# Routed-expert phase: TensorE steps reordered across tiles, and the per-tile expert tables packed into one base-8 word

A Trainium2 kernel in raw Bass, reviewed for correctness before it was run.

## The reference

~~~python
import numpy as np
import jax
import jax.numpy as jnp
def _softmax(x, axis=-1):
    return jax.nn.softmax(x, axis=axis)
def _gelu(x):
    return jax.nn.gelu(x, approximate=True)
def _silu(x):
    return jax.nn.silu(x)
def _sigmoid(x):
    return jax.nn.sigmoid(x)
def _layernorm(x, axis=-1, eps=1e-05):
    m = jnp.mean(x, axis=axis, keepdims=True)
    v = jnp.var(x, axis=axis, keepdims=True)
    return (x - m) / jnp.sqrt(v + eps)
def _scatter_add(tgt, idx, src, axis=0):
    return tgt.at[idx].add(src)
def _segment_sum(src, seg, n):
    return jax.ops.segment_sum(src, seg, n)
kernel_name = 'mk_prb_d1_jaxref_r4_74f626'
def setup_inputs(seed: int=0):
    np.random.seed(seed)
    _w = jnp.asarray
    def _L0_attn_setup():
        import jax, jax.numpy as jnp
        import numpy as np
        D_MODEL = 256
        N_HEADS = 16
        ORDER = 6
        P2 = 2 * ORDER - 1
        EPS_CLAMP = 1e-06
        EPS_DEN = 1e-07
        def _beta_np():
            j = np.arange(ORDER, dtype=np.float32)
            alpha = (j + 1.0) ** (-1.5)
            tail = np.flip(np.cumsum(np.flip(alpha)))
            beta = np.concatenate([np.zeros(1, np.float32), tail[1:].astype(np.float32), np.zeros(ORDER - 1, np.float32)])
            return beta / beta.sum()
        def _cheb(x):
            T = [jnp.ones_like(x), x]
            for _ in range(2, P2):
                T.append(2.0 * x * T[-1] - T[-2])
            return jnp.stack(T, axis=3)
        key = jax.random.key(seed)
        k1, k2, k3 = jax.random.split(key, 3)
        B, S, D = (2, 256, D_MODEL)
        x = jax.random.normal(k1, (B, S, D), dtype=jnp.float32)
        W_in = jax.random.normal(k2, (3 * D, D), dtype=jnp.float32) * 0.02
        W_out = jax.random.normal(k3, (D, D), dtype=jnp.float32) * 0.02
        return {'x': x, 'W_in': W_in, 'W_out': W_out}
    _L0_attn_in = _L0_attn_setup()
    def _L0_ffn_setup():
        import jax, jax.numpy as jnp
        import numpy as np
        H = 256
        I = 512
        E = 8
        B, S = (2, 1024)
        EPS = 1e-05
        INIT = 0.02
        def _layernorm(x, w, b):
            mu = jnp.mean(x, axis=-1, keepdims=True)
            var = jnp.mean(jnp.square(x - mu), axis=-1, keepdims=True)
            return (x - mu) * jax.lax.rsqrt(var + EPS) * w + b
        key = jax.random.key(seed)
        ks = jax.random.split(key, 9)
        return {'hidden_states': jax.random.normal(ks[0], (B, S, H), jnp.float32), 'ln_w': jnp.ones((H,), jnp.float32), 'ln_b': jnp.zeros((H,), jnp.float32), 'router_w': jax.random.normal(ks[1], (H, E), jnp.float32) * INIT, 'gate_w': jax.random.normal(ks[2], (E, H, I), jnp.float32) * INIT, 'up_w': jax.random.normal(ks[3], (E, H, I), jnp.float32) * INIT, 'down_w': jax.random.normal(ks[4], (E, I, H), jnp.float32) * INIT, 'sh_gate': jax.random.normal(ks[5], (H, I), jnp.float32) * INIT, 'sh_up': jax.random.normal(ks[6], (H, I), jnp.float32) * INIT, 'sh_down': jax.random.normal(ks[7], (I, H), jnp.float32) * INIT}
    _L0_ffn_in = _L0_ffn_setup()
    _d = {'L0_attn_x': _L0_attn_in['x'], 'L0_attn_W_in': _L0_attn_in['W_in'], 'L0_attn_W_out': _L0_attn_in['W_out'], 'L0_ffn_ln_w': _L0_ffn_in['ln_w'], 'L0_ffn_ln_b': _L0_ffn_in['ln_b'], 'L0_ffn_router_w': _L0_ffn_in['router_w'], 'L0_ffn_gate_w': _L0_ffn_in['gate_w'], 'L0_ffn_up_w': _L0_ffn_in['up_w'], 'L0_ffn_down_w': _L0_ffn_in['down_w'], 'L0_ffn_sh_gate': _L0_ffn_in['sh_gate'], 'L0_ffn_sh_up': _L0_ffn_in['sh_up'], 'L0_ffn_sh_down': _L0_ffn_in['sh_down']}
    _x0 = _d['L0_attn_x']
    _d['L0_attn_x'] = jax.random.normal(jax.random.fold_in(jax.random.key(seed), 1), (2, 2048, 256), dtype=_x0.dtype)
    del _x0
    return _d
def reference(L0_attn_x, L0_attn_W_in, L0_attn_W_out, L0_ffn_ln_w, L0_ffn_ln_b, L0_ffn_router_w, L0_ffn_gate_w, L0_ffn_up_w, L0_ffn_down_w, L0_ffn_sh_gate, L0_ffn_sh_up, L0_ffn_sh_down):
    def _L0_attn_ref(x, W_in, W_out):
        import jax, jax.numpy as jnp
        import numpy as np
        D_MODEL = 256
        N_HEADS = 16
        ORDER = 6
        P2 = 2 * ORDER - 1
        EPS_CLAMP = 1e-06
        EPS_DEN = 1e-07
        def _beta_np():
            j = np.arange(ORDER, dtype=np.float32)
            alpha = (j + 1.0) ** (-1.5)
            tail = np.flip(np.cumsum(np.flip(alpha)))
            beta = np.concatenate([np.zeros(1, np.float32), tail[1:].astype(np.float32), np.zeros(ORDER - 1, np.float32)])
            return beta / beta.sum()
        def _cheb(x):
            T = [jnp.ones_like(x), x]
            for _ in range(2, P2):
                T.append(2.0 * x * T[-1] - T[-2])
            return jnp.stack(T, axis=3)
        B, S, D = x.shape
        H, Dh = (N_HEADS, D // N_HEADS)
        qkv = jnp.einsum('bsd,ed->bse', x, W_in)
        q, k, v = jnp.split(qkv, 3, axis=-1)
        q = q.reshape(B, S, H, Dh).transpose(0, 2, 1, 3)
        k = k.reshape(B, S, H, Dh).transpose(0, 2, 1, 3)
        v = v.reshape(B, S, H, Dh).transpose(0, 2, 1, 3)
        inv_sqrt_d = 1.0 / jnp.sqrt(jnp.float32(Dh))
        xq = jnp.clip(q * inv_sqrt_d, -1.0 + EPS_CLAMP, 1.0 - EPS_CLAMP)
        xk = jnp.clip(k * inv_sqrt_d, -1.0 + EPS_CLAMP, 1.0 - EPS_CLAMP)
        Tq = _cheb(xq)
        Tk = _cheb(xk)
        beta = jnp.asarray(_beta_np())
        Tv = Tk * v[:, :, :, None, :]
        kv_prefix = jnp.cumsum(Tv, axis=2)
        ks_prefix = jnp.cumsum(Tk.sum(axis=-1), axis=2)
        kv_beta = kv_prefix * beta[None, None, None, :, None]
        k_beta = ks_prefix * beta[None, None, None, :]
        num = (Tq * kv_beta).sum(axis=3)
        den = (Tq.sum(axis=-1) * k_beta).sum(axis=3)
        out_h = num / (den[..., None] + EPS_DEN)
        out = out_h.transpose(0, 2, 1, 3).reshape(B, S, H * Dh)
        return jnp.einsum('bsd,ed->bse', out, W_out)
    def _L0_ffn_ref(hidden_states, ln_w, ln_b, router_w, gate_w, up_w, down_w, sh_gate, sh_up, sh_down):
        import jax, jax.numpy as jnp
        import numpy as np
        H = 256
        I = 512
        E = 8
        B, S = (2, 1024)
        EPS = 1e-05
        INIT = 0.02
        def _layernorm(x, w, b):
            mu = jnp.mean(x, axis=-1, keepdims=True)
            var = jnp.mean(jnp.square(x - mu), axis=-1, keepdims=True)
            return (x - mu) * jax.lax.rsqrt(var + EPS) * w + b
        b, s, h = hidden_states.shape
        normed = _layernorm(hidden_states, ln_w, ln_b)
        xf = normed.reshape(-1, h)
        logits = xf @ router_w
        top_idx = jnp.argmax(logits, axis=-1)
        top_score = jax.nn.sigmoid(jnp.max(logits, axis=-1))
        def body(acc, ew):
            g, u, d, e = ew
            w = jnp.where(top_idx == e, top_score, 0.0)[:, None]
            xe = xf * w
            hmid = jax.nn.silu(xe @ g) * (xe @ u)
            return (acc + hmid @ d, None)
        routed, _ = jax.lax.scan(body, jnp.zeros_like(xf), (gate_w, up_w, down_w, jnp.arange(E)))
        shared = jax.nn.silu(xf @ sh_gate) * (xf @ sh_up) @ sh_down
        moe_out = (routed + shared).reshape(b, s, h)
        return hidden_states + moe_out
    x = L0_attn_x
    xn = _layernorm(x, axis=-1)
    x = x + _L0_attn_ref(xn, L0_attn_W_in, L0_attn_W_out) + _L0_ffn_ref(xn, L0_ffn_ln_w, L0_ffn_ln_b, L0_ffn_router_w, L0_ffn_gate_w, L0_ffn_up_w, L0_ffn_down_w, L0_ffn_sh_gate, L0_ffn_sh_up, L0_ffn_sh_down)
    return x
_drawn_inputs = setup_inputs
def setup_inputs(seed=0):
    import zlib
    import numpy as np
    out = dict(_drawn_inputs(seed))
    spreads = {'L0_ffn_ln_w': (1.0, 0.6), 'L0_ffn_ln_b': (0.0, 0.8)}
    factors = {'L0_attn_W_in': 8.0,
     'L0_attn_W_out': 8.0,
     'L0_ffn_router_w': 8.0,
     'L0_ffn_gate_w': 8.0,
     'L0_ffn_up_w': 8.0,
     'L0_ffn_down_w': 8.0,
     'L0_ffn_sh_gate': 4.609,
     'L0_ffn_sh_up': 4.52,
     'L0_ffn_sh_down': 4.546}
    for name, (base, spread) in spreads.items():
        noise = np.random.default_rng([zlib.crc32(name.encode()), seed]).standard_normal(out[name].shape)
        drawn = base * np.exp(spread * noise) if base else spread * noise
        out[name] = jnp.asarray(drawn.astype(out[name].dtype))
    for name, factor in factors.items():
        out[name] = (out[name] * factor).astype(out[name].dtype)
    return out
~~~

## The kernel before

This version passed the check below.

Parts that the change does not touch are left out, as marked.

~~~python
from contextlib import ExitStack
import numpy as np
import concourse.bass as bass
from concourse import mybir
ALU = mybir.AluOpType
ACT = mybir.ActivationFunctionType
AX = mybir.AxisListType.X
F32 = mybir.dt.float32
F32R = mybir.dt.float32r
I32 = mybir.dt.int32
P = 128
B, S, D = 2, 2048, 256
N = B * S
NT = N // P
BLK = 512
TPB = BLK // P
NB = N // BLK
UNIT = BLK // 2
TPU = UNIT // P
NC = D // P
HEADS = 16
DH = D // HEADS
I = 512
NI = I // P
E = 8
LN_EPS = 1e-5
M = 5
R = M * HEADS
HG = DH // NC
ST = NT + E - 1
PAIRS = (ST - 3) // 2
SLOTS = 2
WCOLS = 2 * NC * I + NI * D
# ... lines 34 to 40 left out
BETA = chebyshev_weights()
SCALE = 16.0 / BETA[0]
A2, A3 = 4 * BETA[1] * SCALE, BETA[2] * SCALE
A4, A5 = 64 * BETA[3] * SCALE, 16 * BETA[4] * SCALE
DEN_EPS = 1e-7 * SCALE
CLIP = float(np.float32(1.0 - 1e-6)) * 4.0
# ... lines 47 to 52 left out
CONST, SENT_COLS = layout(
    ("ident", P), ("before", P), ("upto", P), ("ksum", M * R), ("qsum", M * R), ("tileno", E * ST))
SET, CONST_COLS = layout(
# ... lines 56 to 58 left out
def constants():
# ... lines 60 to 82 left out
    put("tileno", np.broadcast_to(np.arange(ST, dtype=np.float32)[None, None], (P, E, ST)))
    return c
def token_layer_kernel(nc, consts, x, W_in, W_out, ln_w, ln_b, router_w, gate_w, up_w, down_w,
                       sh_gate, sh_up, sh_down, out):
    with ExitStack() as ctx:
        def sb(name, shape, dt=F32):
            return ctx.enter_context(nc.sbuf_tensor(name, shape, dt))
        def bank(name):
            return ctx.enter_context(nc.psum_tensor(name, [P, BLK], F32))
        def sem(name):
            return ctx.enter_context(nc.semaphore(name))
        x_rows = x.rearrange("b s d -> (b s) d")
        out_rows = out.rearrange("b s d -> (b s) d")
        expert_rows = nc.dram_tensor("expert_rows", [N + 1, D], F32, kind="Internal").ap()
        rest_rows = nc.dram_tensor("rest_rows", [N + 1, D], F32, kind="Internal").ap()
        table = nc.dram_tensor("table", [ST * P, 2], I32, kind="Internal").ap()
        def tiles_of(dram):
            return dram[0:N, :].rearrange("(t p) d -> p t d", p=P)
        cst = sb("cst", [P, CONST_COLS])
        def const(name, part=P):
            a, b = CONST[name]
            return cst[0:part, a:b]
        ident = const("ident")
        router = sb("router", [P, NC, E])
        ln_scale = sb("ln_scale", [P, NC])
        ln_shift = sb("ln_shift", [P, NC])
        rounded = sb("rounded", [P, 2 * SLOTS * WCOLS + 4 * D + 2 * I], F32R)
        rounded_at = [0]
        def view(width):
            rounded_at[0] += width
            return rounded[:, rounded_at[0] - width:rounded_at[0]]
        win_hi, win_lo = [view(3 * NC * D).rearrange("p (k s d) -> p k s d", k=NC, s=3) for _ in range(2)]
        xnT_hi, xnT_lo, xfT_hi, xfT_lo = [view(NC * BLK).rearrange("p (c n) -> p c n", c=NC) for _ in range(4)]
        gu_hi, gu_lo = [view(2 * NC * I) for _ in range(2)]
        rounded_at[0] = 2 * SLOTS * WCOLS
        e_xT_hi, e_xT_lo = [[view(D) for _ in range(2)] for _ in range(2)]
        e_hT_hi, e_hT_lo = [view(I) for _ in range(2)]
        down_s = sb("down_s", [P, NI, D])
        wout = sb("wout", [P, NC, D])
        experts = sb("experts", [P, SLOTS * WCOLS])
        work = sb("work", [P, 16, BLK])
        terms = sb("terms", [P, M, NC, UNIT + 1])
# ... lines 125 to 128 left out
        xT_raw = sb("xT_raw", [P, NC, BLK])
        hid = sb("hid", [P, NI, BLK])
        silu = sb("silu", [P, BLK])
        ksb, qsb, acc, prod = [sb(n, [P, TPU * R]) for n in ("ksb", "qsb", "acc", "prod")]
        den = sb("den", [P, TPU * HEADS])
        recip = sb("recip", [P, TPU * HEADS])
        recip_wide = sb("recip_wide", [P, TPU * HEADS, HG])
        NS = 5
        stats = sb("stats", [P, (NB + 1) * TPB * NS])
        stats_now = sb("stats_now", [P, 2 * TPB * NS])
        logit = sb("logit", [P, E, NT])
        expert_ends = sb("expert_ends", [P, E])
        place = sb("place", [P, NT], I32)
        place_now = sb("place_now", [P, TPB], I32)
        entry = sb("entry", [P, NT * 2], I32)
        entry_now = sb("entry_now", [P, TPB * 2], I32)
        sorted_entry = sb("sorted_entry", [P, ST * 2], I32)
        seat_x, seat_r, seat_o = [sb(n, [P, 2], I32) for n in ("seat_x", "seat_r", "seat_o")]
        tile_needs = sb("tile_needs", [1, ST], I32)
        tile_at = sb("tile_at", [1, ST], I32)
        tile_other = sb("tile_other", [1, ST], I32)
        tile_split = sb("tile_split", [1, ST], I32)
        def flat(ap):
            return ap.rearrange("p a b -> p (a b)")
        def pair(ap):
            return ap.rearrange("p (c n) -> p c n", c=NC)
        W = {name: work[:, n, :] for n, name in enumerate(
            ("kraw", "qraw", "uk", "yk", "sk", "rk", "uq", "yq3", "yq2", "sq", "rq", "uy", "ur", "t1", "t2", "t3"))}
        FS = {name: fsum[:, n, :] for n, name in enumerate(
            ("uk", "yk", "sk", "uyk", "urk", "uq", "yq3", "sq", "uyq", "urq"))}
        x_all = flat(work[:, :, :]).rearrange("p (t d) -> p t d", d=D)
        flat_run, flat_fsum = run[:, :, :, :].rearrange("p m c n -> p (m c n)"), flat(fsum[:, :, :])
        ring = [t[:, h * TPB * D:(h + 1) * TPB * D].rearrange("p (t d) -> p t d", d=D) for t in (flat_run, flat_fsum) for h in range(2)]
        logT = hid[0:E, 2, :]
        ring_T = (base, rest)
        raw_gate = experts[:, 0:NC * I]
        raw_up = experts[:, NC * I:2 * NC * I]
        raw_in = experts[:, 2048:2048 + 6 * D].rearrange("p (s c d) -> p s c d", s=3, c=NC)
        raw_out = experts[:, 3584:3584 + 2 * D].rearrange("p (r d) -> p r d", r=2)
        raw_out_c = experts[:, 4096:4096 + 2 * D].rearrange("p (r d) -> p r d", r=2)
        grids = experts[:, 4608:4608 + 6 * E * NT].rearrange("p (k n) -> p k n", k=6)
        moments6 = silu[:, 0:NT * 6].rearrange("p (t s) -> p t s", s=6)
        moments = silu[:, NT * 6:NT * 8].rearrange("p (t s) -> p t s", s=2)
# ... lines 172 to 182 left out
        PIECES = 3
        PIECE = WCOLS // PIECES
# ... lines 185 to 228 left out
        FIRSTS = 16 * (2 + 2 * NC)
        CONSTS = 16 * 2
        INS = 16 * (3 * NC + 1)
        RAWS = 16 * 3
        GROUPS, GB = 2, 4
        def steady(eng):
            eng.sem_inc(passed, 1)
        def piece(slot, n, part=None):
            if part is None:
                return experts[:, bass.ds(slot * WCOLS + n * PIECE, PIECE)]
            return rounded[:, bass.ds(slot * (2 * WCOLS) + (part * WCOLS + n * PIECE), PIECE)]
        def split_hi(act, slot, n):
            act.activation(piece(slot, n, 0), piece(slot, n), ACT.Copy).then_inc(w_high, 1)
        def split_lo(eng, slot, n):
            eng.tensor_tensor(piece(slot, n, 1), piece(slot, n), piece(slot, n, 0).bitcast(F32), ALU.subtract).then_inc(w_low, 1)
        block = ctx.enter_context(nc.Block())
        @block.sync
        def _(sp):
# ... lines 247 to 260 left out
            def load_block(into, b, done):
                sp.dma_start(into[:, :, :], tiles_of(x_rows)[:, bass.ds(b * TPB, TPB), :]).then_inc(done, 16)
            load_block(x_next, 0, x_next_in)
            tileno_at = slice(*CONST["tileno"])
# ... lines 265 to 277 left out
            def load_expert(e):
# ... lines 279 to 281 left out
                sp.dma_start(up.rearrange("p (c n) -> p c n", c=NC), up_w[e].rearrange("(c p) n -> p c n", p=P)).then_inc(w_landed[e], 16)
                sp.dma_start(down.rearrange("p (i n) -> p i n", i=NI), down_w[e].rearrange("(i p) n -> p i n", p=P)).then_inc(w_landed[e], 16)
            def tell_loaded(e):
                sp.wait_ge(w_landed[e], 48)
# ... lines 286 to 293 left out
            def body(b, first, last):
                if not first:
                    sp.wait_ge(rest_done, 2 * b)
                    sp.dma_start(tiles_of(rest_rows)[:, bass.ds((b - 1) * TPB, TPB), :], rest[:, :, :]).then_inc(rest_stored, 16)
                if not last:
                    sp.wait_ge(base_ready, b + 1)
# ... lines 300 to 310 left out
            for e in range(SLOTS, E):
                sp.wait_ge(w_low, PIECES * (e - SLOTS + 1))
                load_expert(e)
                tell_loaded(e)
            sp.wait_ge(rest_stored, 16 * NB)
        @block.gpsimd
        def _(pool):
# ... lines 318 to 350 left out
            POOL_STEPS = 4
# ... lines 352 to 381 left out
            def low_xf(b):
                for k in range(NC):
                    low(b, k, NC + k, xfT_lo, xfT_hi, xfT_lo_ready)
            def copy_stats(b, first=False):
                if not first:
                    pool.wait_ge(base_ready, b)
                pool.tensor_copy(stats_now[:, :], stats[:, bass.ds(b * (TPB * NS), 2 * TPB * NS)]).then_inc(now_copied, 1)
            def store_entries(b):
                pool.wait_ge(entries_stored, 16 * TPB * b)
                steady(pool)
                pool.tensor_copy(place_now[:, :], place[:, bass.ds(b * TPB, TPB)])
                pool.tensor_copy(entry_now[:, :], entry[:, bass.ds(b * TPB * 2, TPB * 2)]).then_inc(entry_copied, 1)
                pool.wait_ge(entry_copied, b + 1)
                steady(pool)
                for j in range(TPB):
                    pool.indirect_dma_start(
                        out=table, out_offset=bass.IndirectOffsetOnAxis(ap=place_now[:, j:j + 1], axis=0),
                        in_=entry_now[:, 2 * j:2 * j + 2], in_offset=None).then_inc(entries_stored, 16)
            def body(b, first, last):
                if not first:
# ... lines 402 to 441 left out
            def seat(into, set_, t, h):
                pool.tensor_copy(into[:, h:h + 1], sorted_entry[:, bass.ds(2 * t, 1)]).then_inc(set_, 1)
            def gather_row(t, i, h):
                seat(seat_x, seat_x_set, t, h)
                pool.wait_ge(seat_x_set, t + 1)
                steady(pool)
                pool.indirect_dma_start(out=e_rows[h], out_offset=None, in_=expert_rows,
                                        in_offset=bass.IndirectOffsetOnAxis(ap=seat_x[:, h:h + 1], axis=0)).then_inc(row_in[h], 16)
            def gather_rest(t, i, h):
                seat(seat_r, seat_r_set, t, h)
                pool.wait_ge(seat_r_set, t + 1)
                steady(pool)
                pool.indirect_dma_start(out=e_rest[h], out_offset=None, in_=rest_rows,
                                        in_offset=bass.IndirectOffsetOnAxis(ap=seat_r[:, h:h + 1], axis=0)).then_inc(rest_in[h], 16)
            def tile(t, i, h, rows_ahead=True, rest_ahead=True):
                if rows_ahead:
                    pool.wait_ge(xT_ps, t + 2)
# ... lines 459 to 467 left out
                pool.indirect_dma_start(out=out_rows, out_offset=bass.IndirectOffsetOnAxis(ap=seat_o[:, h:h + 1], axis=0),
                                        in_=e_y[h], in_offset=None, bounds_check=N - 1, oob_is_err=False).then_inc(out_stored[h], 16)
                if rest_ahead:
                    pool.wait_ge(rest_in[h], 16 * i + 16)
# ... lines 472 to 486 left out
            tile(ST - 1, PAIRS + 1, 0, False, False)
            pool.wait_ge(out_stored[0], 16 * (PAIRS + 2))
            pool.wait_ge(out_stored[1], 16 * (PAIRS + 1))
        @block.scalar
        def _(act):
# ... lines 492 to 654 left out
            act.activation(entry[:, :].bitcast(F32).rearrange("p (t c) -> p t c", c=2)[:, :, 1:2], best.unsqueeze(2),
                           ACT.Sigmoid).then_inc(score_ready, 1)
            body(0, True, False)
            with act.Fori(1, NB - 1) as b:
                body(b, False, False)
            body(NB - 1, False, True)
            widen(2 * NB - 1)
            act.wait_ge(u_ps, NI * NB)
            act.wait_ge(w_loaded, 2)
            for n in range(PIECES):
                split_hi(act, 1, n)
            act.wait_ge(quot_ready, 2 * NB)
            act.wait_ge(entries_back, 16)
            score = sorted_entry[:, :].bitcast(F32)
            def keep_xT(t, i, h):
                act.wait_ge(xT_ps, t + 1)
                act.wait_ge(xT_lo_ready, t)
                steady(act)
                for c in range(NC):
                    ins = affine(e_xT[:, c * P:(c + 1) * P], pT[:, c * P:(c + 1) * P], c)
                ins.then_inc(xT_kept, 1)
                act.wait_ge(xT_kept, t + 1)
                act.wait_ge(eu_ps[h], i)
                steady(act)
                act.activation(e_xT_hi[h], e_xT, ACT.Copy).then_inc(xT_hi_ready, 1)
            def expert_gate(t, h):
                act.wait_ge(eg_ps, t + 1)
                act.wait_ge(ehid_ready, t)
                act.activation(e_silu, e_gate[h][:, :], ACT.Silu, scale=score[:, bass.ds(2 * t + 1, 1)]).then_inc(esilu_ready, 1)
            def keep_hT(t):
                act.wait_ge(hT_ps, t + 1)
                act.wait_ge(y_ps, t)
                steady(act)
                act.activation(e_hT_hi, pQ[:, :], ACT.Copy).then_inc(hT_hi_ready, 1)
            def tile(t, i, h, ahead=True):
                e = act.value_load(tile_split[0:1, bass.ds(t, 1)], min_val=0, max_val=E - 1)
                other = act.value_load(tile_other[0:1, bass.ds(t, 1)], min_val=0, max_val=SLOTS - 1)
                with act.If(e > 0):
                    act.wait_ge(w_loaded, e + 1)
                    act.wait_ge(eu_ps[1 - h], i + h)
                    steady(act)
                    split_hi(act, other, 0)
                expert_gate(t, h)
                keep_hT(t - 1)
                if ahead:
                    keep_xT(t + 1, i + h, 1 - h)
                with act.If(e > 0):
                    split_hi(act, other, 1)
                    act.wait_ge(y_ps, t)
                    steady(act)
                    split_hi(act, other, 2)
            keep_xT(0, 0, 0)
            expert_gate(0, 0)
            keep_xT(1, 0, 1)
            with act.Fori(0, PAIRS) as i:
                tile(2 * i + 1, i, 1)
                tile(2 * i + 2, i + 1, 0)
            tile(ST - 2, PAIRS, 1)
            tile(ST - 1, PAIRS + 1, 0, False)
            keep_hT(ST - 1)
        @block.vector
        def _(dve):
            steps = [0]
            def stat_op(ins):
                steps[0] += 1
                ins.then_inc(stat_step, 1)
                dve.wait_ge(stat_step, steps[0])
            for g in range(GROUPS):
                at = slice(g * GB * TPB, (g + 1) * GB * TPB)
# ... lines 724 to 734 left out
                both_rstd = stat[:, at, 0:3:2].rearrange("p t k -> p k t")
                stat_op(dve.tensor_scalar(v[:, 0, :], var, LN_EPS, None, ALU.add))
                dve.scalar_tensor_tensor(v[:, 1, :], v[:, 0, :], LN_EPS, v[:, 0, :], ALU.mult, ALU.add).then_inc(var_ready, 1)
                dve.wait_ge(var_ready, g + 1)
# ... lines 739 to 754 left out
                for k, s in ((1, 0), (3, 2)):
                    dve.scalar_tensor_tensor(stat[:, at, k], mean, -1.0, stat[:, at, s], ALU.mult, ALU.mult)
                dve.tensor_scalar(stat[:, at, 4], stat[:, at, 0], 1.0, None, ALU.add).then_inc(stats_ready, 1)
            dve.wait_ge(in_loaded, INS)
            for r in range(2):
                ins = dve.tensor_copy(raw_out_c[:, r, :].rearrange("p (c h g) -> p c h g", c=NC, g=HG),
                                      raw_out[:, r, :].rearrange("p (h c g) -> p c h g", c=NC, g=HG))
            ins.then_inc(out_sorted, 1)
            rsteps = [0]
            def route_op(ins):
                rsteps[0] += 1
                ins.then_inc(route_step, 1)
                dve.wait_ge(route_step, rsteps[0])
            def by_tile(ap):
                return ap.rearrange("p e t -> p t e")
            equal, ranked, onehot, upto, where, sums = (grids[:, k, :].rearrange("p (e t) -> p e t", e=E) for k in range(6))
            first = hid[:, 1, 64:64 + NT]
            seats_f = hid[:, 1, 96:96 + NT]
            tiles_i = hid[:, 1, 128:128 + E].bitcast(I32)
            tiles_f, starts = (hid[:, 1, 136 + 8 * k:144 + 8 * k] for k in range(2))
            ends = expert_ends[:, :]
            past = grids[0:1, 0:2, :].rearrange("p a b -> p (a b)")[:, 0:E * ST].rearrange("p (e t) -> p e t", e=E)
            expert, wrap, column = (grids[0:1, 3, 64 * k:64 * k + ST] for k in range(3))
            dve.wait_ge(logit_ready, NB)
            dve.wait_ge(const_loaded, CONSTS)
            dve.wait_ge(const_set, 4)
            dve.tensor_reduce(best, by_tile(logit[:, :, :]), AX, ALU.max).then_inc(best_ready, 1)
            dve.wait_ge(best_ready, 1)
            route_op(dve.tensor_tensor(equal, logit[:, :, :], best[:, None, :].to_broadcast([P, E, NT]), ALU.is_equal))
            route_op(dve.tensor_tensor(ranked, equal, rank, ALU.mult))
            route_op(dve.tensor_reduce(first, by_tile(ranked), AX, ALU.max))
            dve.tensor_tensor(onehot, ranked, first[:, None, :].to_broadcast([P, E, NT]), ALU.is_equal).then_inc(onehot_ready, 1)
            for s in range(3):
                dve.wait_ge(whi_ready, s + 1)
                dve.tensor_tensor(win_lo[:, :, s, :], pair((pK, pV, pQ)[s][:, :]), win_hi[:, :, s, :].bitcast(F32),
                                  ALU.subtract).then_inc(wlo_ready, 1)
            dve.wait_ge(before_ps, 1)
            flat_upto, flat_sums = upto.rearrange("p e t -> p (e t)"), sums.rearrange("p e t -> p (e t)")
            route_op(dve.tensor_tensor_scan(flat_upto, flat(tilemask), pR[:, 0:E * NT], 0.0, ALU.mult, ALU.add))
            route_op(dve.tensor_tensor(flat_sums, flat_upto, pR[:, 0:E * NT], ALU.subtract))
            route_op(dve.tensor_tensor(where.rearrange("p e t -> p (e t)"), flat_sums, pS[:, 0:E * NT], ALU.add))
            route_op(dve.tensor_scalar(tiles_i, upto[:, :, NT - 1], float(P - 1), None, ALU.add))
            route_op(dve.tensor_scalar(tiles_i, tiles_i, P.bit_length() - 1, None, ALU.arith_shift_right))
            route_op(dve.tensor_scalar(tiles_f, tiles_i, 1.0, None, ALU.max))
            route_op(dve.tensor_tensor_scan(ends, tiles_f, tiles_f, 0.0, ALU.add, ALU.bypass))
            route_op(dve.tensor_tensor(starts, ends, tiles_f, ALU.subtract))
            route_op(dve.tensor_scalar(starts, starts, float(P), None, ALU.mult))
            route_op(dve.tensor_tensor(sums, where, starts.unsqueeze(2).to_broadcast([P, E, NT]), ALU.add))
            route_op(dve.tensor_tensor(where, sums, onehot, ALU.mult))
            route_op(dve.tensor_reduce(seats_f, by_tile(where), AX, ALU.add))
            dve.tensor_copy(place[:, :], seats_f).then_inc(place_ready, 1)
            DEN_STEPS = 5
# ... lines 807 to 814 left out
            def denominator(u, b, keep):
# ... lines 816 to 822 left out
                if keep:
                    dve.tensor_scalar(acc[:, 0:R], acc[:, 0:R], KEEP(b), None, ALU.mult).then_inc(acc_kept, 1)
                dve.wait_ge(recip_ready, u)
                dve.tensor_reduce(den[:, :], prod[:, :].rearrange("p (j m h) -> p j h m", j=TPU, m=M), AX,
                                  ALU.add).then_inc(den_step, 1)
                dve.wait_ge(den_step, DEN_STEPS * u + 4)
                dve.tensor_scalar(den[:, :], den[:, :], DEN_EPS, None, ALU.add).then_inc(den_step, 1)
                dve.wait_ge(den_step, DEN_STEPS * u + 5)
                dve.wait_ge(wide_ready, u)
# ... lines 832 to 836 left out
            def KEEP(b):
                at = CONST["keep"][0] + 1
                return cst[:, bass.ds(b + at, 1)]
            def hidden(b, n):
                dve.wait_ge(silu_ready, NI * b + n + 1)
# ... lines 842 to 852 left out
            UNIT_STEPS = 19
            def unit(b, a, first):
                u = 2 * b + a
                count[0] = 0
                def step(ins):
                    ins.then_inc(dve_step, 1)
                    count[0] += 1
# ... lines 860 to 888 left out
                if a == 1:
                    denominator(u - 1, b, False)
                elif not first:
                    denominator(u - 1, b - 1, True)
                dve.wait_ge(rk_ready, u + 1)
                g4 = dve.scalar_tensor_tensor(term(3), sk, -0.125, v, ALU.add, ALU.mult).then_inc(v_used, 1)
                g5 = step(dve.scalar_tensor_tensor(term(4), rk, -5.0 / 64, term(0), ALU.add, ALU.mult))
                if a == 1:
                    hidden(b, 1)
# ... lines 898 to 906 left out
                need(r3)
                p3 = step(dve.scalar_tensor_tensor(t1, yq3, -0.75 * A3, sum_(2), ALU.add, ALU.mult))
                dve.wait_ge(rq_ready, u + 1)
                need(r5)
                p5 = step(dve.scalar_tensor_tensor(t2, rq, -5.0 / 64 * A5, sum_(4), ALU.add, ALU.mult))
                p2 = step(dve.scalar_tensor_tensor(t3, yq2, -0.5 * A2, sum_(1), ALU.add, ALU.mult))
                need(p5)
                a1 = step(dve.tensor_tensor(t1, t1, t2, ALU.add))
                if a == 0 and not first:
                    add_rest(b - 1)
                if a == 1:
                    hidden(b, 2)
                need(a1)
                p4 = step(dve.scalar_tensor_tensor(t2, sq, -0.125 * A4, sum_(3), ALU.add, ALU.mult))
                a2 = step(dve.tensor_tensor(t1, t1, sum_(0), ALU.add))
                need(p4)
                a3 = step(dve.tensor_tensor(t3, t3, t2, ALU.add))
                need(a2)
                a4 = step(dve.tensor_tensor(t1, t1, uq, ALU.mult))
                if a == 0:
                    sums_of_k(u, b, first)
                else:
                    hidden(b, 3)
                need(a4)
                dve.wait_ge(out_ps, 2 * b)
                numer = step(dve.tensor_tensor(num[:, a], t1, t3, ALU.add))
                if a == 0:
                    step(dve.tensor_copy(terms[:, :, :, 0:1], run[:, :, :, UNIT:UNIT + 1]))
                else:
                    step(dve.tensor_scalar(terms[:, :, :, 0:1], run[:, :, :, UNIT:UNIT + 1], KEEP(b), None, ALU.mult))
                if a == 0:
                    hidden(b, 0)
                else:
                    sums_of_k(u, b, True)
                assert count[0] == UNIT_STEPS, count[0]
            dve.wait_ge(zero_set, 3)
            dve.wait_ge(pads_stored, 80)
            for r in range(GB):
                dve.wait_ge(normed_stored[r], 16 * GROUPS)
            unit(0, 0, True)
            route_op(dve.tensor_tensor(past, const("tileno", 1).rearrange("p (e t) -> p e t", e=E),
                                       ends[0:1, :].unsqueeze(2).to_broadcast([1, E, ST]), ALU.is_ge))
            route_op(dve.tensor_reduce(expert, by_tile(past), AX, ALU.add))
            route_op(dve.tensor_scalar(expert, expert, float(E - 1), None, ALU.min))
            route_op(dve.tensor_copy(column, expert))
            for k in range(SLOTS, E, SLOTS):
                route_op(dve.tensor_scalar(wrap, expert, float(k), -float(SLOTS), ALU.is_ge, ALU.mult))
                route_op(dve.tensor_tensor(column, column, wrap, ALU.add))
            dve.tensor_scalar(tile_at[:, :], column, float(2 * WCOLS), None, ALU.mult)
            dve.tensor_scalar(tile_other[:, :], column, -1.0, 1.0, ALU.mult, ALU.add)
            dve.tensor_scalar(tile_needs[:, :], expert, float(PIECES), float(PIECES), ALU.mult, ALU.add)
            begins, follower = wrap, column
            route_op(dve.memset(begins[:, 0:1], 0.0))
            route_op(dve.tensor_tensor(begins[:, 1:ST], expert[:, 1:ST], expert[:, 0:ST - 1], ALU.subtract))
            route_op(dve.tensor_scalar(follower, expert, 1.0, None, ALU.add))
            route_op(dve.tensor_tensor(follower, follower, begins, ALU.mult))
            route_op(dve.tensor_scalar(begins, follower, float(E), None, ALU.is_lt))
            dve.tensor_tensor(tile_split[:, :], follower, begins, ALU.mult).then_inc(map_ready, 1)
            unit(0, 1, True)
            with dve.Fori(1, NB) as b:
                unit(b, 0, False)
                unit(b, 1, False)
            denominator(2 * NB - 1, NB - 1, True)
            quotient(2 * NB - 1, 1)
            add_rest(NB - 1)
            score = sorted_entry[:, :].bitcast(F32)
            dve.wait_ge(entries_back, 16)
            def expert_hidden(t, i, h):
                dve.wait_ge(esilu_ready, t + 1)
                dve.wait_ge(eu_ps[h], i + 1)
                if not isinstance(t, int) or t > 1:
                    dve.wait_ge(hT_ps, t - 1)
                dve.scalar_tensor_tensor(e_hid[h], e_up[h][:, :], score[:, bass.ds(2 * t + 1, 1)], e_silu,
                                         ALU.mult, ALU.mult).then_inc(ehid_ready, 1)
            def expert_out(t, i, h):
                dve.wait_ge(y_ps, t + 1)
                dve.wait_ge(rest_in[h], 16 * i + 16)
                dve.wait_ge(out_stored[h], 16 * i)
                dve.tensor_tensor(e_y[h], e_rest[h], pS[:, 0:D], ALU.add).then_inc(y_ready, 1)
            def low_xT(t, h):
                dve.wait_ge(xT_hi_ready, t + 1)
                dve.tensor_tensor(e_xT_lo[h], e_xT, e_xT_hi[h].bitcast(F32), ALU.subtract).then_inc(xT_lo_ready, 1)
            def low_hT(t):
                dve.wait_ge(hT_hi_ready, t + 1)
                dve.tensor_tensor(e_hT_lo, pQ[:, :], e_hT_hi.bitcast(F32), ALU.subtract).then_inc(hT_lo_ready, 1)
            def tile(t, i, h, ahead=True):
                e = dve.value_load(tile_split[0:1, bass.ds(t, 1)], min_val=0, max_val=E - 1)
                other = dve.value_load(tile_other[0:1, bass.ds(t, 1)], min_val=0, max_val=SLOTS - 1)
                with dve.If(e > 0):
                    dve.wait_ge(w_high, e * PIECES + 1)
                    split_lo(dve, other, 0)
                low_hT(t - 1)
                expert_hidden(t, i, h)
                if ahead:
                    low_xT(t + 1, 1 - h)
                expert_out(t - 1, i - 1 + h, 1 - h)
                with dve.If(e > 0):
                    for n in range(1, PIECES):
                        dve.wait_ge(w_high, e * PIECES + (n + 1))
                        split_lo(dve, other, n)
            low_xT(0, 0)
            dve.wait_ge(w_low, PIECES)
            dve.wait_ge(w_high, 2 * PIECES)
            for n in range(PIECES):
                split_lo(dve, 1, n)
            low_xT(1, 1)
            expert_hidden(0, 0, 0)
            with dve.Fori(0, PAIRS) as i:
                tile(2 * i + 1, i, 1)
                tile(2 * i + 2, i + 1, 0)
            tile(ST - 2, PAIRS, 1)
            tile(ST - 1, PAIRS + 1, 0, False)
            low_hT(ST - 1)
            expert_out(ST - 1, PAIRS + 1, 0)
        @block.tensor
        def _(pe):
            pe.wait_ge(first_loaded, FIRSTS)
            def turn(b, g, r):
# ... lines 1025 to 1078 left out
            pe.matmul(pS[:, 0:E * NT], const("before"), grids[:, 2, :], start=True, stop=True)
            pe.matmul(pR[:, 0:E * NT], const("ones"), grids[:, 2, :], start=True, stop=True).then_inc(before_ps, 1)
            def product(ps, terms_):
                n = 3 * len(terms_)
# ... lines 1083 to 1132 left out
            def prefix(u):
                pe.wait_ge(ksb_ready, u + 1)
                pe.wait_ge(quot_ready, u)
                pe.matmul(prefix_at, const("upto"), ksb[:, :], start=True, stop=False)
                pe.matmul(prefix_at, const("ones"), acc[:, :], start=False, stop=True).then_inc(prefix_ps, 1)
            def spread(u):
                pe.wait_ge(wide_ready, u + 1)
# ... lines 1140 to 1193 left out
            pe.wait_ge(gu_lo_ready, 2)
            body(0, True, False)
            with pe.Fori(1, NB - 1) as b:
                body(b, False, False)
            body(NB - 1, False, True)
            spread(2 * NB - 1)
            down_shared(NB - 1, 1)
            project_out(NB - 1)
            pe.wait_ge(map_ready, 1)
            pe.wait_ge(rest_done, 2 * NB)
            def turn_rows(t, i, h):
                pe.wait_ge(row_in[h], 16 * i + 16)
                pe.wait_ge(xT_kept, t)
# ... lines 1207 to 1209 left out
            def split_product(ps, lhs_hi, lhs_lo, at, width, parts):
                passes = [(lhs, part, k) for lhs, part in ((lhs_hi, 0), (lhs_hi, 1), (lhs_lo, 0)) for k in range(parts)]
                for n, (lhs, part, k) in enumerate(passes):
                    ins = pe.matmul(ps, lhs[:, k * P:(k + 1) * P], rounded[:, bass.ds(at + (part * WCOLS + k * width), width)],
                                    start=(n == 0), stop=(n == len(passes) - 1))
                return ins
            def up_or_gate(t, h, part, at):
                ps, done = ((e_gate[h], eg_ps), (e_up[h], eu_ps[h]))[part]
                split_product(ps[:, :], e_xT_hi[h], e_xT_lo[h], at + part * PIECE, I, NC).then_inc(done, 1)
            def turn_hidden(t, h):
                pe.wait_ge(ehid_ready, t + 1)
                pe.wait_ge(hT_lo_ready, t)
                for n in range(NI):
                    ins = pe.transpose(pQ[:, n * P:(n + 1) * P], e_hid[h][:, n * P:(n + 1) * P], ident)
                ins.then_inc(hT_ps, 1)
            def down(t, at):
                pe.wait_ge(hT_lo_ready, t + 1)
                pe.wait_ge(y_ready, t)
                split_product(pS[:, 0:D], e_hT_hi, e_hT_lo, at + 2 * PIECE, D, NI).then_inc(y_ps, 1)
            def tile(t, i, h, ahead, behind):
                needs = pe.value_load(tile_needs[0:1, bass.ds(t, 1)], min_val=PIECES, max_val=PIECES * E)
                pe.wait_ge(w_low, needs)
                steady(pe)
                at = pe.value_load(tile_at[0:1, bass.ds(t, 1)], min_val=0, max_val=(SLOTS - 1) * 2 * WCOLS)
                pe.wait_ge(xT_lo_ready, t + 1)
                up_or_gate(t, h, 0, at)
                if ahead:
                    i1, h1 = (i, 1) if h == 0 else (i + 1, 0)
                    turn_rows(t + 1, i1, h1)
                if behind:
                    turn_hidden(t - 1, 1 - h)
                up_or_gate(t, h, 1, at)
                if behind:
                    before = pe.value_load(tile_at[0:1, bass.ds(t - 1, 1)], min_val=0, max_val=(SLOTS - 1) * 2 * WCOLS)
                    down(t - 1, before)
            turn_rows(0, 0, 0)
            tile(0, 0, 0, True, False)
            with pe.Fori(0, PAIRS) as i:
                tile(2 * i + 1, i, 1, True, True)
                tile(2 * i + 2, i + 1, 0, True, True)
            tile(ST - 2, PAIRS, 1, True, True)
            tile(ST - 1, PAIRS + 1, 0, False, True)
            turn_hidden(ST - 1, 0)
            down(ST - 1, pe.value_load(tile_at[0:1, ST - 1:ST], min_val=0, max_val=(SLOTS - 1) * 2 * WCOLS))
_INS = ["L0_attn_x", "L0_attn_W_in", "L0_attn_W_out", "L0_ffn_ln_w", "L0_ffn_ln_b", "L0_ffn_router_w", "L0_ffn_gate_w",
        "L0_ffn_up_w", "L0_ffn_down_w", "L0_ffn_sh_gate", "L0_ffn_sh_up", "L0_ffn_sh_down"]
def kernel(**inputs):
    import numpy as _np
    import concourse.bacc as _bacc
    from concourse import mybir as _mybir
    from concourse.bass_utils import run_bass_kernel_spmd as _run
    nc = _bacc.Bacc("TRN2", target_bir_lowering=False, num_devices=1)
    arrays, args = {"constants": constants()}, []
    for name in _INS:
        arrays[name] = _np.ascontiguousarray(inputs[name])
    for name, a in arrays.items():
        args.append(nc.dram_tensor(name, a.shape, _mybir.dt.from_np(a.dtype), kind="ExternalInput").ap())
    out = nc.dram_tensor("out", (B, S, D), _mybir.dt.float32, kind="ExternalOutput").ap()
    token_layer_kernel(nc, *args, out)
    r = _run(nc, [arrays], core_ids=[0])
    return r.results[0]["out"]
~~~

## The change

The expert phase is re-pipelined so that TensorE ends each step with the next tile's gate product and turns tile t's hidden rows in step t, not one trip later. ScalarE accordingly evacuates the turned hidden rows before it evaluates the next gate. The three tables `tile_needs`, `tile_at` and `tile_other` give way to one word per tile, `tile_expert`, which holds the next, current and previous expert as base-8 digits. TensorE loads that word once per step and derives weight columns and semaphore targets with `//` and `%`, while ScalarE and VectorE take the slot from `e % SLOTS`.

~~~diff
--- before.py
+++ after.py
@@ -143,11 +143,9 @@
         entry = sb("entry", [P, NT * 2], I32)
         entry_now = sb("entry_now", [P, TPB * 2], I32)
         sorted_entry = sb("sorted_entry", [P, ST * 2], I32)
         seat_x, seat_r, seat_o = [sb(n, [P, 2], I32) for n in ("seat_x", "seat_r", "seat_o")]
-        tile_needs = sb("tile_needs", [1, ST], I32)
-        tile_at = sb("tile_at", [1, ST], I32)
-        tile_other = sb("tile_other", [1, ST], I32)
+        tile_expert = sb("tile_expert", [1, ST], I32)
         tile_split = sb("tile_split", [1, ST], I32)
         def flat(ap):
             return ap.rearrange("p a b -> p (a b)")
         def pair(ap):
@@ -687,23 +685,23 @@
                 steady(act)
                 act.activation(e_hT_hi, pQ[:, :], ACT.Copy).then_inc(hT_hi_ready, 1)
             def tile(t, i, h, ahead=True):
                 e = act.value_load(tile_split[0:1, bass.ds(t, 1)], min_val=0, max_val=E - 1)
-                other = act.value_load(tile_other[0:1, bass.ds(t, 1)], min_val=0, max_val=SLOTS - 1)
+                slot = e % SLOTS
                 with act.If(e > 0):
                     act.wait_ge(w_loaded, e + 1)
                     act.wait_ge(eu_ps[1 - h], i + h)
                     steady(act)
-                    split_hi(act, other, 0)
+                    split_hi(act, slot, 0)
+                keep_hT(t - 1)
                 expert_gate(t, h)
-                keep_hT(t - 1)
                 if ahead:
                     keep_xT(t + 1, i + h, 1 - h)
                 with act.If(e > 0):
-                    split_hi(act, other, 1)
+                    split_hi(act, slot, 1)
                     act.wait_ge(y_ps, t)
                     steady(act)
-                    split_hi(act, other, 2)
+                    split_hi(act, slot, 2)
             keep_xT(0, 0, 0)
             expert_gate(0, 0)
             keep_xT(1, 0, 1)
             with act.Fori(0, PAIRS) as i:
@@ -773,9 +771,10 @@
             tiles_i = hid[:, 1, 128:128 + E].bitcast(I32)
             tiles_f, starts = (hid[:, 1, 136 + 8 * k:144 + 8 * k] for k in range(2))
             ends = expert_ends[:, :]
             past = grids[0:1, 0:2, :].rearrange("p a b -> p (a b)")[:, 0:E * ST].rearrange("p (e t) -> p e t", e=E)
-            expert, wrap, column = (grids[0:1, 3, 64 * k:64 * k + ST] for k in range(3))
+            expert, begins, follower = (grids[0:1, 3, 64 * k:64 * k + ST] for k in range(3))
+            around = grids[0:1, 4, 0:ST]
             dve.wait_ge(logit_ready, NB)
             dve.wait_ge(const_loaded, CONSTS)
             dve.wait_ge(const_set, 4)
             dve.tensor_reduce(best, by_tile(logit[:, :, :]), AX, ALU.max).then_inc(best_ready, 1)
@@ -947,16 +946,12 @@
             route_op(dve.tensor_tensor(past, const("tileno", 1).rearrange("p (e t) -> p e t", e=E),
                                        ends[0:1, :].unsqueeze(2).to_broadcast([1, E, ST]), ALU.is_ge))
             route_op(dve.tensor_reduce(expert, by_tile(past), AX, ALU.add))
             route_op(dve.tensor_scalar(expert, expert, float(E - 1), None, ALU.min))
-            route_op(dve.tensor_copy(column, expert))
-            for k in range(SLOTS, E, SLOTS):
-                route_op(dve.tensor_scalar(wrap, expert, float(k), -float(SLOTS), ALU.is_ge, ALU.mult))
-                route_op(dve.tensor_tensor(column, column, wrap, ALU.add))
-            dve.tensor_scalar(tile_at[:, :], column, float(2 * WCOLS), None, ALU.mult)
-            dve.tensor_scalar(tile_other[:, :], column, -1.0, 1.0, ALU.mult, ALU.add)
-            dve.tensor_scalar(tile_needs[:, :], expert, float(PIECES), float(PIECES), ALU.mult, ALU.add)
-            begins, follower = wrap, column
+            route_op(dve.scalar_tensor_tensor(around[:, 1:ST], expert[:, 1:ST], float(E), expert[:, 0:ST - 1], ALU.mult, ALU.add))
+            route_op(dve.tensor_scalar(around[:, 0:1], expert[:, 0:1], float(E), None, ALU.mult))
+            route_op(dve.scalar_tensor_tensor(tile_expert[:, 0:ST - 1], expert[:, 1:ST], float(E * E), around[:, 0:ST - 1], ALU.mult, ALU.add))
+            dve.tensor_copy(tile_expert[:, ST - 1:ST], around[:, ST - 1:ST])
             route_op(dve.memset(begins[:, 0:1], 0.0))
             route_op(dve.tensor_tensor(begins[:, 1:ST], expert[:, 1:ST], expert[:, 0:ST - 1], ALU.subtract))
             route_op(dve.tensor_scalar(follower, expert, 1.0, None, ALU.add))
             route_op(dve.tensor_tensor(follower, follower, begins, ALU.mult))
@@ -990,21 +985,21 @@
                 dve.wait_ge(hT_hi_ready, t + 1)
                 dve.tensor_tensor(e_hT_lo, pQ[:, :], e_hT_hi.bitcast(F32), ALU.subtract).then_inc(hT_lo_ready, 1)
             def tile(t, i, h, ahead=True):
                 e = dve.value_load(tile_split[0:1, bass.ds(t, 1)], min_val=0, max_val=E - 1)
-                other = dve.value_load(tile_other[0:1, bass.ds(t, 1)], min_val=0, max_val=SLOTS - 1)
+                slot = e % SLOTS
                 with dve.If(e > 0):
                     dve.wait_ge(w_high, e * PIECES + 1)
-                    split_lo(dve, other, 0)
+                    split_lo(dve, slot, 0)
                 low_hT(t - 1)
                 expert_hidden(t, i, h)
                 if ahead:
                     low_xT(t + 1, 1 - h)
                 expert_out(t - 1, i - 1 + h, 1 - h)
                 with dve.If(e > 0):
                     for n in range(1, PIECES):
                         dve.wait_ge(w_high, e * PIECES + (n + 1))
-                        split_lo(dve, other, n)
+                        split_lo(dve, slot, n)
             low_xT(0, 0)
             dve.wait_ge(w_low, PIECES)
             dve.wait_ge(w_high, 2 * PIECES)
             for n in range(PIECES):
@@ -1225,33 +1220,35 @@
             def down(t, at):
                 pe.wait_ge(hT_lo_ready, t + 1)
                 pe.wait_ge(y_ready, t)
                 split_product(pS[:, 0:D], e_hT_hi, e_hT_lo, at + 2 * PIECE, D, NI).then_inc(y_ps, 1)
-            def tile(t, i, h, ahead, behind):
-                needs = pe.value_load(tile_needs[0:1, bass.ds(t, 1)], min_val=PIECES, max_val=PIECES * E)
-                pe.wait_ge(w_low, needs)
-                steady(pe)
-                at = pe.value_load(tile_at[0:1, bass.ds(t, 1)], min_val=0, max_val=(SLOTS - 1) * 2 * WCOLS)
-                pe.wait_ge(xT_lo_ready, t + 1)
-                up_or_gate(t, h, 0, at)
+            def step(t, i, h, ahead=True, behind=True):
+                experts_now = pe.value_load(tile_expert[0:1, bass.ds(t, 1)], min_val=0, max_val=E ** 3 - 1)
+                def column(e):
+                    return (e % SLOTS) * (2 * WCOLS)
                 if ahead:
-                    i1, h1 = (i, 1) if h == 0 else (i + 1, 0)
-                    turn_rows(t + 1, i1, h1)
+                    turn_rows(t + 1, i + h, 1 - h)
+                up_or_gate(t, h, 1, column(experts_now // E))
                 if behind:
-                    turn_hidden(t - 1, 1 - h)
-                up_or_gate(t, h, 1, at)
-                if behind:
-                    before = pe.value_load(tile_at[0:1, bass.ds(t - 1, 1)], min_val=0, max_val=(SLOTS - 1) * 2 * WCOLS)
-                    down(t - 1, before)
+                    down(t - 1, column(experts_now))
+                turn_hidden(t, h)
+                if ahead:
+                    e = experts_now // E ** 2
+                    pe.wait_ge(w_low, e * PIECES + PIECES)
+                    steady(pe)
+                    pe.wait_ge(xT_lo_ready, t + 2)
+                    up_or_gate(t + 1, 1 - h, 0, column(e))
             turn_rows(0, 0, 0)
-            tile(0, 0, 0, True, False)
+            pe.wait_ge(w_low, PIECES)
+            pe.wait_ge(xT_lo_ready, 1)
+            up_or_gate(0, 0, 0, 0)
+            step(0, 0, 0, behind=False)
             with pe.Fori(0, PAIRS) as i:
-                tile(2 * i + 1, i, 1, True, True)
-                tile(2 * i + 2, i + 1, 0, True, True)
-            tile(ST - 2, PAIRS, 1, True, True)
-            tile(ST - 1, PAIRS + 1, 0, False, True)
-            turn_hidden(ST - 1, 0)
-            down(ST - 1, pe.value_load(tile_at[0:1, ST - 1:ST], min_val=0, max_val=(SLOTS - 1) * 2 * WCOLS))
+                step(2 * i + 1, i, 1)
+                step(2 * i + 2, i + 1, 0)
+            step(ST - 2, PAIRS, 1)
+            step(ST - 1, PAIRS + 1, 0, ahead=False)
+            down(ST - 1, pe.value_load(tile_expert[0:1, ST - 1:ST], min_val=0, max_val=E ** 2 - 1) // E % SLOTS * (2 * WCOLS))
 _INS = ["L0_attn_x", "L0_attn_W_in", "L0_attn_W_out", "L0_ffn_ln_w", "L0_ffn_ln_b", "L0_ffn_router_w", "L0_ffn_gate_w",
         "L0_ffn_up_w", "L0_ffn_down_w", "L0_ffn_sh_gate", "L0_ffn_sh_up", "L0_ffn_sh_down"]
 def kernel(**inputs):
     import numpy as _np
~~~

## The check

The check is the build for the chip, then a run in the instruction-level simulator with its race detector on. The run must end, and the outputs must be finite and agree with the reference within bounds. The ways it can end:

A. it passes
B. a data race: two accesses to the same memory (SBUF, PSUM or DRAM) that nothing orders, a PSUM bank conflict among them
C. a semaphore race: a wait that different increments can meet, or an increment or clear that is not ordered with a wait and can change what the wait sees
D. deadlock or hang: instructions wait on each other for ever, whether the build finds the cycle, the simulator stops, or the run times out
E. NaN or inf turns up in an output or on the way
F. wrong values: finite, but they differ from the reference by more than the check allows
G. a read of memory that was never written or still holds another tile's data, or an access out of bounds
H. the build refuses the kernel: no space, an operand or instruction that the hardware rules do not allow, or a check of the builder such as low-precision accumulation
I. the chip stops the program with an error

## The review, before the run

Sizes: ST = 39, PAIRS = 18, WCOLS = 3072, PIECE = 1024. Steps are 0, then 1..36 in the loop, then 37 and 38.

**Deadlock, the largest risk of a reorder.** PE step t runs rows(t+1), up(t), down(t-1), turn_hidden(t), gate(t+1).
- rows(t+1) needs `xT_kept` t+1, which ACT gives in tile t-1.
- down(t-1) needs `hT_lo_ready` t. DVE gives it early in tile t, from ACT `keep_hT(t-1)`, which needs turn_hidden(t-1) of step t-1 and `y_ps` t-1, also of step t-1.
- turn_hidden(t) needs `ehid_ready` t+1. That needs `expert_gate(t)`, fed by gate(t) of step t-1, and up(t), already issued.
- gate(t+1) needs `xT_lo_ready` t+2. `keep_xT(t+1)` in ACT tile t waits on TensorE only for rows(t+1) and up(t-1), and on DVE for `low_xT(t)`, from DVE tile t-1.
- ACT now has `keep_hT(t-1)` ahead of `expert_gate(t)`. DVE also takes `low_hT(t-1)` before `expert_hidden(t)`, so the orders agree.

The hard case is an expert with a single tile t. Its successor is split during tile t, and `pe.wait_ge(w_low, e * PIECES + PIECES)` stands at the end of step t. ACT's last split waits for `y_ps` t, which is down(t-1), issued earlier in step t. DVE's `expert_out(t-1)` needs the same value. No cycle.

The prologue closes too. If expert[1] = 1, the wait is for 6, and DVE has split expert 1 before `expert_hidden(0)`. At the tail, turn_hidden(38) comes in step 38 and the last down follows, so `hT_ps` and `y_ps` both reach 39. rows(t+1) still precedes down(t-1), so the visible Pool waits keep their order.

**Buffer reuse.**
- `e_gate[1-h]`: gate(t+1) follows `ehid_ready` t+1, hence `expert_gate(t-1)` has finished.
- `e_up[h]`: up(t) follows turn_hidden(t-1), hence `expert_hidden(t-2)` has finished.
- `pQ`: `pe.wait_ge(hT_lo_ready, t)` covers both readers of tile t-1.
- `pS`: `y_ready` t-1 before down(t-1). `pT`: `xT_kept`.
- `e_hid[h]`: DVE waits for `hT_ps` t-1. `e_hT_hi`: `y_ps` t in `keep_hT(t)`.
- `e_xT_hi[1-h]`: `eu_ps[1-h]` at i+h means up(t-1) is done, and gate(t-1) still precedes it.
- Weight slots: gate and up pieces are overwritten after up(t-1), the down piece after down(t-1). gate(t) may overlap the split but reads the other slot.
- First use of the banks: rows(0), gate(0), rows(1), up(0) is the old sequence unchanged.

**Packed word.** `around[t]` = 8·expert[t] + expert[t-1], and `tile_expert[t]` adds 64·expert[t+1]. The last entry is `around` alone, at most 63, matching `max_val=E ** 2 - 1`. All values stay at or below 511, exact in fp32 and int32. `x // 8 % 2` is the current parity, `x % 2` the previous one (8 is even), and `x // 64` the next expert. expert[0] is always 0 because every expert gets at least one tile, so the literal column 0 and `w_low` of 3 are right. `tile_split` holds expert+1, so `e % SLOTS` equals the old `1 - column`.

**Scratch.** `around` lies in grid 4, the dead `where`, whose last reader ran under `route_op`. Grid 3 shares the raw down piece of slot 1 and is used until `map_ready`, so the existing guard for loading that piece should cover grid 4 as well. Every element is written before it is read. The uncounted `tensor_copy` of the last entry precedes the `map_ready` increment on the same engine, as the old table writes did.

**Indices.** `turn_rows(t + 1, i + h, 1 - h)` equals the old `i1, h1` for both parities.

**Least trust.** `//` and `%` on loaded values: the builder must lower them and bound the result to 0..1, or the slices of `experts` and `rounded` look out of range. The code shown before used only sums and products. Second is the omitted Pool and sync code.

A 82%, B 4%, C 2%, D 4%, E 0.5%, F 2%, G 1%, H 4%, I 0.5%

Forecast: A.

## The result

The version passed the check.

## Why

By the code shown, the reorder holds because every wait on TensorE still comes after the TensorE work that its answer depends on, and because the buffers it reuses stay behind waits that cover their last readers.

**The weight wait at the end of a step.** In `step(t)` the code order is the row turn for t+1, up(t), `down(t - 1, column(experts_now))`, `turn_hidden(t, h)`, then `pe.wait_ge(w_low, e * PIECES + PIECES)` and gate(t+1). The hard case is one of experts 1 to 6 with a single tile t, because its successor is split during tile t (expert 1 is split in the prologue, and expert 7 has no successor).
- The last high split on ScalarE follows `act.wait_ge(y_ps, t)`, and that count comes from down(t-1). Down(t-1) precedes the weight wait in the same step.
- VectorE reaches its last splits only after `expert_out(t - 1, i - 1 + h, 1 - h)`, which needs the same count.

Had the weight wait stood above `down`, TensorE would wait for splits that wait for a product behind TensorE's own wait, a deadlock whenever one of experts 1 to 6 has one tile (not run).

**The first step.** The VectorE prologue runs `low_xT(1, 1)` before `expert_hidden(0, 0, 0)`. `low_xT(1, 1)` needs ScalarE's `keep_xT(1, 0, 1)`, which needs the turned rows of tile 1. `step(0, ...)` issues `turn_rows` before `turn_hidden`, so `ehid_ready` can reach 1. With those two calls exchanged, the start would hang (not run).

**PSUM reuse without a wait of its own.** Gate(t+1) overwrites the `e_gate` bank last read for tile t-1, and the gate call waits for no reader of that bank. `turn_hidden` has already waited on `pe.wait_ge(ehid_ready, t + 1)`, which implies that `expert_gate(t)` and all earlier ones are done. `low_xT(t+1)`, behind `xT_lo_ready`, implies the same. `pQ` is guarded by `pe.wait_ge(hT_lo_ready, t)` and `pS` by `pe.wait_ge(y_ready, t)`, called with t-1 in the steps.

**Weight slots.** The split for the next expert overwrites the slot of the expert before. `act.wait_ge(eu_ps[1 - h], i + h)` means up(t-1) is done, and gate(t-1) came before it. The third piece waits for down(t-1). Gate(t) may run beside the split, but it reads the other slot.

**Counts.** With ST = 39, rows, gates, ups, hidden turns and downs each number 39. One row turn and one gate precede step 0, steps 0 to 37 give 38 of each, and the last down follows step 38.

**The packed word.** An entry is 64·next + 8·current + previous, at most 511, which equals `E ** 3 - 1`. Since 8 and 64 are even, `experts_now % SLOTS` is the parity of the previous expert and `experts_now // E % SLOTS` that of the current one. The first expert is always 0 because `tiles_f` is at least 1, so the literal column 0 is right. `tile_split` holds expert + 1, so `e % SLOTS` is the old `1 - column`. An odd digit base would have picked wrong slots and given wrong numbers (not run).

**The swap on ScalarE.** `keep_hT(t - 1)` before `expert_gate(t, h)` closes no cycle. By the code, the old order would not have closed one either, so the swap reads as a speed matter (not run).

**What stays open.** Both versions passed, and no run with a part left out is shown. The routing drawn in the check is not shown either, so whether any expert had a single tile is not known, and the hard case above rests on the code alone. The pass shows that the builder accepts `//` and `%` on loaded values, but not how it lowers them.

## On a chip

Nothing shown runs this version on a chip, so the gain in time from the new order is open, and so is agreement there. The Trainium skill's PSUM page says that two engines on one bank and quadrant at once raise an error without any stall; the semaphores in the code keep them apart, as the simulator's race detector confirms only for the simulated run.

## The review in hindsight

The forecast was right. The step that decided it was placing down(t-1) ahead of the weight wait within one step, in "ACT's last split waits for `y_ps` t, which is down(t-1), issued earlier in step t". That took the hardest case, an expert with one tile, and followed all three engines through it.

The word least trusted, `//` and `%` on loaded values, was a fair choice: the code shown before the change has no `//` or `%` on such values, so it could not settle the question. The pass did.

There are two small gaps. The list of reused buffers leaves out `e_xT_lo`, `e_hT_lo` and `e_silu`. They are safe through waits in the code: `xT_hi_ready` behind `eu_ps`, `hT_hi_ready` behind `y_ps`, and `ehid_ready` t in `expert_gate`. The prologue is checked for the weight count, but the chain from the rows of tile 1 through `low_xT(1, 1)` to `expert_hidden(0, 0, 0)` is not spelled out, although it is a place where the new early `turn_hidden` could have hung.

## What to carry to other kernels

When work on one engine is moved across trips, list that engine's new order and check for each wait that everything its answer needs stands earlier in the list. Do this for the shortest case, such as an expert with one tile, and for the prologue, where the other engines run in a different order than in the loop. When a product moves ahead of a wait, find which remaining wait still covers the last reader of its bank. When tables are packed into one word, check the largest value, the ends of the table, and that the digit base keeps every derived remainder right.
